# A change to a kernel

A Trainium2 kernel in raw Bass for eight cores. Each change is traced through the code before it is run; then its result is given, and at the end why.

## The inputs

From the reference program:

~~~python
kernel_name = 'mk_recurrent_d1_jaxref_2048_3093e5'
def setup_inputs(seed: int = 0):
    np.random.seed(seed)
    _w = jnp.asarray
    def _L0_attn_setup():
        import jax, jax.numpy as jnp
        import numpy as np
        D_MODEL = 2048
        N_STATE = 256
        RANK = 64
        LEVELS = int(np.log2(N_STATE))
        B, S = (4, 4096)
        def _apply_butterfly(state, A_factors):
            b, s, n = state.shape
            x = state.reshape((b, s) + (2,) * LEVELS)
            for lvl in range(LEVELS):
                ax = 2 + lvl
                x = jnp.moveaxis(jnp.tensordot(x, A_factors[lvl], axes=[[ax], [0]]), -1, ax)
            return x.reshape(b, s, n)
        key = jax.random.key(seed)
        ks = jax.random.split(key, 7)
        u = jax.random.normal(ks[0], (B, S, D_MODEL), dtype=jnp.float32)
        A_factors = jax.random.normal(ks[1], (LEVELS, 2, 2), dtype=jnp.float32)
        A_factors = A_factors / jnp.linalg.norm(A_factors, axis=-1, keepdims=True)
        W_b_rank = jax.random.normal(ks[2], (D_MODEL, RANK), dtype=jnp.float32) * (1.0 / np.sqrt(D_MODEL))
        W_b_state = jax.random.normal(ks[3], (RANK, N_STATE), dtype=jnp.float32) * (1.0 / np.sqrt(RANK))
        W_c_rank = jax.random.normal(ks[4], (N_STATE, RANK), dtype=jnp.float32) * (1.0 / np.sqrt(N_STATE))
        W_c_model = jax.random.normal(ks[5], (RANK, D_MODEL), dtype=jnp.float32) * (1.0 / np.sqrt(RANK))
        D_vec = jax.random.normal(ks[6], (D_MODEL,), dtype=jnp.float32) * 0.02
        return {'u': u, 'A_factors': A_factors, 'W_b_rank': W_b_rank, 'W_b_state': W_b_state, 'W_c_rank': W_c_rank, 'W_c_model': W_c_model, 'D_vec': D_vec}
    _L0_attn_in = _L0_attn_setup()
    def _L0_ffn_setup():
        import jax, jax.numpy as jnp
        import numpy as np
        QMAX = 127.0
        QMIN = -128.0
        key = jax.random.key(seed)
        k1, k2, k3 = jax.random.split(key, 3)
        B, N, D, O = (4, 4096, 2048, 2048)
        x = jax.random.normal(k1, (B, N, D), dtype=jnp.float32)
        weight = jax.random.normal(k2, (O, D), dtype=jnp.float32)
        bias = jax.random.normal(k3, (O,), dtype=jnp.float32)
        return {'x': x, 'weight': weight, 'bias': bias}
    _L0_ffn_in = _L0_ffn_setup()
    _d = {
        "L0_attn_u": _L0_attn_in["u"],
        "L0_attn_A_factors": _L0_attn_in["A_factors"],
        "L0_attn_W_b_rank": _L0_attn_in["W_b_rank"],
        "L0_attn_W_b_state": _L0_attn_in["W_b_state"],
        "L0_attn_W_c_rank": _L0_attn_in["W_c_rank"],
        "L0_attn_W_c_model": _L0_attn_in["W_c_model"],
        "L0_attn_D_vec": _L0_attn_in["D_vec"],
        "L0_ffn_weight": _L0_ffn_in["weight"],
        "L0_ffn_bias": _L0_ffn_in["bias"],
    }
    _x0 = _d["L0_attn_u"]
    _d["L0_attn_u"] = jax.random.normal(jax.random.fold_in(jax.random.key(seed), 1), (8, 4096, 2048), dtype=_x0.dtype)
    del _x0
    return _d
~~~

## The kernel

This version passes the check below.

~~~python
import numpy as np
import concourse.bass as bass
import concourse.mybir as mybir
from concourse.bass_utils import run_bass_kernel_spmd
from contextlib import ExitStack
F32 = mybir.dt.float32
F16 = mybir.dt.float16
ALU = mybir.AluOpType
AX = mybir.AxisListType
ACT = mybir.ActivationFunctionType
C = 32
NT = 16
D = 2048
EPS = 1e-5
M32 = float(1.5 * 2.0 ** 23)
M16 = 1536.0
NU = 6
NX = 4
SR = 8
NS = 4
NM, VS, QM, PW, RP, XS, A2 = 0, 1, 2, 3, 5, 7, 8
def ring(i, n):
    return 16 * (i // n + 1)
def build():
    nc = bass.Bass("TRN2", target_bir_lowering=False,
                   detect_race_conditions=False)
    u_h = nc.dram_tensor("u", [C * 128, D], F32, kind="ExternalInput").ap()
    A_h = nc.dram_tensor("A", [8, 2, 2], F32, kind="ExternalInput").ap()
    wbr_h = nc.dram_tensor("Wbr", [D, 64], F32, kind="ExternalInput").ap()
    wbs_h = nc.dram_tensor("Wbs", [64, 256], F32, kind="ExternalInput").ap()
    wcr_h = nc.dram_tensor("Wcr", [256, 64], F32, kind="ExternalInput").ap()
    wcm_h = nc.dram_tensor("Wcm", [64, D], F32, kind="ExternalInput").ap()
    dv_h = nc.dram_tensor("Dv", [D], F32, kind="ExternalInput").ap()
    wff_h = nc.dram_tensor("Wff", [D, D], F32, kind="ExternalInput").ap()
    bias_h = nc.dram_tensor("bias", [D], F32, kind="ExternalInput").ap()
    out_h = nc.dram_tensor("out", [C * 128, D], F32, kind="ExternalOutput").ap()
    with ExitStack() as es:
        sb = lambda n, s, dt=F32: es.enter_context(nc.sbuf_tensor(n, s, dt))
        pes = ExitStack()
        stg = [pes.enter_context(nc.sbuf_tensor(f"stg{i}", [128, D], F32)) for i in range(NS)]
        wq = pes.enter_context(nc.sbuf_tensor("wq", [128, 2, D], F16))
        pes.close()
        y16 = sb("y16", [128, 2, D], F16)
        zs = sb("zs", [128, 2, D], F16)
        xn = sb("xn", [128, 2, D], F16)
        uB5 = sb("ub5", [128, D])
        uB4 = sb("ub4", [128, D])
        ub = [sb(f"ub{i}", [128, D]) for i in range(4)] + [uB4, uB5]
        wT = sb("wT", [128, NT, D], F16)
        drep = sb("drep", [128, D], F16)
        brep = sb("brep", [128, D], F16)
        q32 = sb("q32", [128, D])
        v16 = sb("v16", [128, 2, D], F16)
        xT = sb("xT", [128, NX, NT, 128], F16)
        wbr16 = sb("wbr16", [128, NT, 64], F16)
        wcm16 = sb("wcm16", [128, D], F16)
        z2sb = sb("z2sb", [128, 2, 128], F16)
        stats = sb("stats", [128, SR, 16])
        wstat = sb("wstat", [128, NT, 4])
        exn = sb("exn", [128, 2])
        cst = sb("cst", [128, 1])
        ones32 = sb("ones32", [128, 128])
        ones16 = sb("ones16", [1, 128], F16)
        ident = sb("ident", [128, 128])
        ident16 = sb("ident16", [128, 128], F16)
        abuf = sb("abuf", [1, 32])
        arep = sb("arep", [64, 32])
        wbsA = sb("wbsA", [64, 256])
        wbsB = sb("wbsB", [64, 256])
        wbsT = sb("wbsT", [128, 2, 64])
        wcrS = sb("wcrS", [128, 2, 64])
        wsmT = sb("wsmT", [64, 128])
        wbrS = sb("wbrS", [128, NT, 64])
        ffnps = es.enter_context(nc.psum_tensor("ffnps", [128, D], F32))
        pps = ExitStack()
        tps = pps.enter_context(nc.psum_tensor("tps", [128, 2, NT, 128], F16))
        pps.close()
        zps = es.enter_context(nc.psum_tensor("zps", [128, D], F32))
        sem = lambda n: es.enter_context(nc.semaphore(n))
        ab_ld = sem("ab_ld")
        sm_ld = sem("sm_ld")
        wbr_ld = sem("wbr_ld")
        wcm_ld = sem("wcm_ld")
        row_ld = sem("row_ld")
        w_ld = [sem(f"w_ld{i}") for i in range(NS)]
        u_ld = [sem(f"u_ld{i}") for i in range(NU)]
        x_tr = [sem(f"x_tr{i}") for i in range(NX)]
        o_st = [sem(f"o_st{i}") for i in range(NU)]
        o_last = sem("o_last")
        d_cst = sem("d_cst")
        d_bf = sem("d_bf")
        d_ws = sem("d_ws")
        d_wd = sem("d_wd")
        d_we = sem("d_we")
        d_qm = sem("d_qm")
        d_pw = sem("d_pw")
        d_sc = sem("d_sc")
        d_v = sem("d_v")
        d_rnd = sem("d_rnd")
        d_t = sem("d_t")
        d_s = sem("d_s")
        d_y = sem("d_y")
        d_sg = sem("d_sg")
        d_out = sem("d_out")
        a_pre = sem("a_pre")
        a_wbr = sem("a_wbr")
        a_wq = sem("a_wq")
        a_we = sem("a_we")
        a_sum = sem("a_sum")
        a_sq = sem("a_sq")
        a_xn = sem("a_xn")
        a_z2 = sem("a_z2")
        a_zs = sem("a_zs")
        a_silu = sem("a_silu")
        p_pre = sem("p_pre")
        p_wt = sem("p_wt")
        p_z2 = sem("p_z2")
        p_z3 = sem("p_z3")
        p_ffn = sem("p_ffn")
        g_iota = sem("g_iota")
        g_pow = sem("g_pow")
        block = es.enter_context(nc.Block())
        st = lambda c, k, n=1: stats[:, c % SR, k:k + n]
        L = C - 1
        PARTS = [(0, 1024), (1024, 1536), (1536, 2048)]
        ycount = lambda c, h: 2 * c + h + 1 if c >= 2 else 2 * h + c + 1
        ybank = lambda c, h: h if c >= 2 else c
        zcount = lambda c, h: 4 * (c // 2) + 2 * h + c % 2 + 1
        @block.sync
        def _(sync):
            def uload(c):
                if c >= NU:
                    sync.wait_ge(o_st[c % NU], ring(c - NU, NU))
                sync.dma_start(out=ub[c % NU][:],
                               in_=u_h[c * 128:(c + 1) * 128, :]).then_inc(u_ld[c % NU], 16)
            def transpose(c):
                sync.wait_ge(d_v, c + 1)
                if c >= NX:
                    sync.wait_ge(p_ffn, ycount(c - NX, 1))
                sync.dma_start_transpose(out=xT[:, c % NX, :, :],
                                         in_=v16[:, c % 2, :]).then_inc(x_tr[c % NX], 16)
            sync.wait_ge(w_ld[0], 16)
            uload(0)
            uload(1)
            sync.dma_start(out=ub[3][0:64, :], in_=wcm_h).then_inc(wcm_ld, 16)
            uload(2)
            transpose(0)
            transpose(1)
            sync.wait_ge(a_pre, 6)
            uload(3)
            sync.wait_ge(a_wq, NT)
            sync.wait_ge(p_wt, NT)
            uload(4)
            transpose(2)
            transpose(3)
            uload(5)
            transpose(4)
            uload(6)
            transpose(5)
            uload(7)
            for a in range(4, C - 2, 2):
                if a + 4 < C:
                    uload(a + 4)
                transpose(a + 2)
                transpose(a + 3)
                if a + 5 < C:
                    uload(a + 5)
            for k, (lo, hi) in enumerate(PARTS):
                sync.wait_ge(d_out, L + k + 1)
                sync.dma_start(out=out_h[L * 128:C * 128, lo:hi],
                               in_=ub[L % NU][:, lo:hi]).then_inc(o_last, 16)
            for i in range(NU - 1):
                sync.wait_ge(o_st[(L - NU + 1 + i) % NU], ring(L - NU + 1 + i, NU))
            sync.wait_ge(o_last, 48)
        @block.scalar
        def _(scalar):
            scalar.preload_act_table(ACT.Silu)
            scalar.dma_start(out=abuf[:], in_=A_h.rearrange("a b c -> (a b c)").rearrange(
                "(a b) -> a b", a=1)).then_inc(ab_ld, 16)
            scalar.dma_start(out=wbsA[:], in_=wbs_h).then_inc(sm_ld, 16)
            scalar.dma_start(out=wcrS[:], in_=wcr_h.rearrange("(j p) n -> p j n", p=128)
                             ).then_inc(sm_ld, 16)
            scalar.dma_start(out=wbrS[:], in_=wbr_h.rearrange("(t p) n -> p t n", p=128)
                             ).then_inc(wbr_ld, 16)
            def evict(done, dst, src):
                scalar.wait_ge(p_pre, done)
                scalar.activation(out=dst, in_=src, func=ACT.Identity).then_inc(a_pre, 1)
            def quant(oc):
                scalar.wait_ge(d_ws, 3 * oc + 3)
                if oc >= 2:
                    scalar.wait_ge(p_wt, oc - 1)
                scalar.activation(out=wq[:, oc % 2, :], in_=stg[oc % NS][:], func=ACT.Identity,
                                  scale=wstat[:, oc, 2:3], bias=cst[:, 0:1]).then_inc(a_wq, 1)
            def wevict(oc):
                scalar.wait_ge(p_wt, oc + 1)
                scalar.activation(out=wT[:, 8:16, oc * 128:(oc + 1) * 128],
                                  in_=tps[:, oc % 2, 8:16, :],
                                  func=ACT.Identity).then_inc(a_we, 1)
            def msum(c):
                scalar.wait_ge(u_ld[c % NU], ring(c, NU))
                if c >= 1:
                    scalar.wait_ge(d_qm, c)
                if c >= SR:
                    scalar.wait_ge(d_y, 2 * (c - SR) + 2)
                scalar.activation(out=q32[:], in_=ub[c % NU][:], func=ACT.Identity,
                                  scale=-1.0 / D, accum_out=st(c, NM)).then_inc(a_sum, 1)
            def msquare(c):
                scalar.wait_ge(a_sum, c + 1)
                scalar.activation(out=q32[:], in_=ub[c % NU][:], func=ACT.Square,
                                  bias=st(c, NM), accum_out=st(c, VS)).then_inc(a_sq, 1)
            def moments(c):
                msum(c)
                msquare(c)
            def xnorm(c):
                scalar.wait_ge(d_v, c + 1)
                if c >= 2:
                    scalar.wait_ge(d_s, c - 1)
                scalar.activation(out=xn[:, c % 2, :], in_=v16[:, c % 2, :], func=ACT.Identity,
                                  scale=st(c, XS)).then_inc(a_xn, 1)
            def z2evict(p):
                scalar.wait_ge(p_z2, 2 * p + 2)
                if p >= 2:
                    scalar.wait_ge(p_z3, 4 * (p - 2) + 4)
                scalar.activation(out=z2sb[:, p % 2, :], in_=zps[:, 0:128] if p else ffnps[:, 1024:1152],
                                  func=ACT.Identity).then_inc(a_z2, 1)
            def zevict(c, h):
                if c >= 2:
                    scalar.wait_ge(d_out, c - 1)
                scalar.wait_ge(p_z3, zcount(c, h))
                scalar.activation(out=zs[:, c % 2, h * 1024:(h + 1) * 1024],
                                  in_=zps[:, (c % 2) * 1024:(c % 2 + 1) * 1024], func=ACT.Identity,
                                  scale=st(c, XS)).then_inc(a_zs, 1)
            def silu(c):
                scalar.wait_ge(d_y, ycount(c, 1))
                scalar.activation(out=y16[:, c % 2, :], in_=y16[:, c % 2, :],
                                  func=ACT.Silu).then_inc(a_silu, 1)
            evict(1, arep[:], ffnps[0:64, 0:32])
            evict(2, drep[:], zps[:])
            evict(3, brep[:], ffnps[:])
            evict(4, wbsT[:], ffnps[:, 0:128].rearrange("p (a b) -> p a b", a=2))
            evict(5, wsmT[:], ffnps[0:64, 512:640])
            scalar.wait_ge(d_cst, 7)
            SUM = {2: 0, 4: 1, 8: 2, 11: 3}
            for oc in range(NT):
                if oc in SUM:
                    msum(SUM[oc])
                if oc - 1 in SUM:
                    msquare(SUM[oc - 1])
                quant(oc)
                if oc >= 1:
                    wevict(oc - 1)
                if oc == 5:
                    evict(6, wcm16[:], ffnps[:])
                if oc == 7:
                    scalar.wait_ge(wbr_ld, 16)
                    scalar.activation(out=wbr16[:], in_=wbrS[:], func=ACT.Identity).then_inc(a_wbr, 1)
                if oc == 10:
                    z2evict(0)
            wevict(NT - 1)
            xnorm(0)
            xnorm(1)
            zevict(0, 0)
            zevict(1, 0)
            moments(4)
            zevict(0, 1)
            zevict(1, 1)
            silu(0)
            z2evict(1)
            xnorm(2)
            moments(5)
            silu(1)
            xnorm(3)
            for a in range(2, C, 2):
                zevict(a, 0)
                if a > 2:
                    silu(a - 1)
                if a > 2 and a + 3 < C:
                    moments(a + 3)
                zevict(a + 1, 0)
                if a > 2 and a + 4 < C:
                    moments(a + 4)
                zevict(a, 1)
                silu(a)
                zevict(a + 1, 1)
                if a == 2:
                    moments(a + 4)
                if a + 2 < C:
                    xnorm(a + 2)
                    z2evict(a // 2 + 1)
                    xnorm(a + 3)
            for k, (lo, hi) in enumerate(PARTS):
                scalar.wait_ge(d_y, 2 * L + k + 1)
                scalar.activation(out=y16[:, L % 2, lo:hi], in_=y16[:, L % 2, lo:hi],
                                  func=ACT.Silu).then_inc(a_silu, 1)
        @block.vector
        def _(vector):
            vector.memset(exn[:], -0.5).then_inc(d_cst, 1)
            vector.memset(ones32[:], 1.0).then_inc(d_cst, 1)
            vector.memset(ones16[:], 1.0).then_inc(d_cst, 1)
            vector.memset(cst[:, 0:1], M16).then_inc(d_cst, 1)
            vector.wait_ge(g_iota, 1)
            vector.tensor_single_scalar(out=ident[:], in_=ident[:], scalar=0.0,
                                        op=ALU.is_equal).then_inc(d_cst, 1)
            vector.wait_ge(d_cst, 5)
            vector.tensor_copy(out=ident16[:], in_=ident[:]).then_inc(d_cst, 1)
            vector.engine_nop().then_inc(d_cst, 1)
            vector.wait_ge(a_pre, 1)
            vector.wait_ge(sm_ld, 32)
            cur, nxt = wbsA, wbsB
            for lvl in range(8):
                s = 2 ** (7 - lvl)
                vsrc = cur.ap().rearrange("p (nb two s) -> p nb two s", two=2, s=s)
                vdst = nxt.ap().rearrange("p (nb two s) -> p nb two s", two=2, s=s)
                for j in range(2):
                    vector.tensor_scalar(out=vdst[:, :, j, :], in0=vsrc[:, :, 1, :],
                                         scalar1=arep[:, 4 * lvl + 2 + j:4 * lvl + 3 + j],
                                         scalar2=None, op0=ALU.mult).then_inc(d_bf, 1)
                for j in range(2):
                    vector.wait_ge(d_bf, 4 * lvl + 1 + j)
                    vector.scalar_tensor_tensor(out=vdst[:, :, j, :], in0=vsrc[:, :, 0, :],
                                                scalar=arep[:, 4 * lvl + j:4 * lvl + j + 1],
                                                in1=vdst[:, :, j, :], op0=ALU.mult,
                                                op1=ALU.add).then_inc(d_bf, 1)
                vector.wait_ge(d_bf, 4 * lvl + 4)
                cur, nxt = nxt, cur
            def wscale(oc):
                vector.wait_ge(w_ld[oc % NS], ring(oc, NS))
                vector.reduce_max(out=wstat[:, oc, 0:1], in_=stg[oc % NS][:], axis=AX.X,
                                  apply_absolute_value=True).then_inc(d_ws, 1)
                vector.wait_ge(d_ws, 3 * oc + 1)
                vector.tensor_scalar(out=wstat[:, oc, 1:2], in0=wstat[:, oc, 0:1], scalar1=1e-8,
                                     scalar2=1.0 / 127.0, op0=ALU.max,
                                     op1=ALU.mult).then_inc(d_ws, 1)
                vector.wait_ge(d_ws, 3 * oc + 2)
                vector.reciprocal(out=wstat[:, oc, 2:3], in_=wstat[:, oc, 1:2]).then_inc(d_ws, 1)
            def wback(oc):
                vector.wait_ge(a_wq, oc + 1)
                vector.tensor_scalar(out=wq[:, oc % 2, :], in0=wq[:, oc % 2, :], scalar1=M16,
                                     scalar2=wstat[:, oc, 1:2], op0=ALU.subtract,
                                     op1=ALU.mult).then_inc(d_wd, 1)
            def wevict(oc):
                vector.wait_ge(p_wt, oc + 1)
                vector.tensor_copy(out=wT[:, 0:8, oc * 128:(oc + 1) * 128],
                                   in_=tps[:, oc % 2, 0:8, :]).then_inc(d_we, 1)
            def rowmax(c):
                vector.wait_ge(a_sq, c + 1)
                vector.reduce_max(out=st(c, QM), in_=q32[:], axis=AX.X).then_inc(d_qm, 1)
                vector.tensor_scalar(out=st(c, PW), in0=st(c, VS), scalar1=127.0 * 127.0 / D,
                                     scalar2=127.0 * 127.0 * EPS, op0=ALU.mult,
                                     op1=ALU.add).then_inc(d_pw, 1)
                vector.wait_ge(d_qm, c + 1)
                vector.wait_ge(d_pw, 2 * c + 1)
                vector.scalar_tensor_tensor(out=st(c, PW + 1), in0=st(c, PW), scalar=1e-24,
                                            in1=st(c, QM), op0=ALU.mult,
                                            op1=ALU.max).then_inc(d_pw, 1)
            def scaled(c):
                vector.wait_ge(g_pow, c + 1)
                vector.tensor_scalar(out=st(c, XS), in0=st(c, PW + 1), scalar1=st(c, RP + 1),
                                     scalar2=st(c, RP), op0=ALU.mult,
                                     op1=ALU.mult).then_inc(d_sc, 1)
                vector.tensor_scalar(out=st(c, A2), in0=st(c, RP + 1), scalar1=127.0,
                                     scalar2=None, op0=ALU.mult).then_inc(d_sc, 1)
                if c >= 2:
                    vector.wait_ge(x_tr[(c - 2) % NX], ring(c - 2, NX))
                    vector.wait_ge(a_xn, c - 1)
                vector.wait_ge(d_sc, 2 * c + 2)
                vector.tensor_scalar(out=v16[:, c % 2, :], in0=ub[c % NU][:], scalar1=st(c, NM),
                                     scalar2=st(c, A2), op0=ALU.add,
                                     op1=ALU.mult).then_inc(d_v, 1)
            def rnd(c):
                vector.wait_ge(p_z2, 2 * (c // 2) + 2)
                sl = xT[:, c % NX, :, :].rearrange("p a b -> p (a b)")
                vector.tensor_scalar(out=sl, in0=sl, scalar1=M32, scalar2=M32, op0=ALU.add,
                                     op1=ALU.subtract).then_inc(d_rnd, 1)
            def yhalf(c, h):
                b = ybank(c, h)
                vector.wait_ge(p_ffn, ycount(c, h))
                if c == 0:
                    vector.wait_ge(a_wq, NT)
                vector.scalar_tensor_tensor(out=y16[:, c % 2, h * 1024:(h + 1) * 1024],
                                            in0=ffnps[:, b * 1024:(b + 1) * 1024],
                                            scalar=st(c, XS),
                                            in1=brep[:, h * 1024:(h + 1) * 1024],
                                            op0=ALU.mult, op1=ALU.add).then_inc(d_y, 1)
            def dterm(c):
                vector.wait_ge(a_xn, c + 1)
                vector.tensor_mul(out=xn[:, c % 2, :], in0=xn[:, c % 2, :],
                                  in1=drep[:]).then_inc(d_t, 1)
            def ssum(c):
                vector.wait_ge(d_t, c + 1)
                vector.wait_ge(a_zs, zcount(c, 1))
                vector.tensor_add(out=zs[:, c % 2, :], in0=zs[:, c % 2, :],
                                  in1=xn[:, c % 2, :]).then_inc(d_s, 1)
            def gate(c):
                vector.wait_ge(a_silu, c + 1)
                vector.wait_ge(d_s, c + 1)
                vector.tensor_mul(out=zs[:, c % 2, :], in0=zs[:, c % 2, :],
                                  in1=y16[:, c % 2, :]).then_inc(d_sg, 1)
                vector.wait_ge(d_sg, c + 1)
                vector.tensor_add(out=ub[c % NU][:], in0=zs[:, c % 2, :],
                                  in1=ub[c % NU][:]).then_inc(d_out, 1)
            for oc in range(NT):
                wscale(oc)
                if oc >= 1:
                    wback(oc - 1)
                if oc >= 2:
                    wevict(oc - 2)
                if oc == 4:
                    rowmax(0)
                if oc == 5:
                    scaled(0)
                if oc == 6:
                    rowmax(1)
                if oc == 7:
                    scaled(1)
                if oc == 10:
                    rowmax(2)
                if oc == 11:
                    rnd(0)
                    rnd(1)
            wback(NT - 1)
            yhalf(0, 0)
            wevict(NT - 2)
            wevict(NT - 1)
            rowmax(3)
            scaled(2)
            yhalf(1, 0)
            scaled(3)
            dterm(0)
            dterm(1)
            yhalf(0, 1)
            rowmax(4)
            ssum(0)
            ssum(1)
            rnd(2)
            rnd(3)
            scaled(4)
            yhalf(1, 1)
            gate(0)
            rowmax(5)
            gate(1)
            scaled(5)
            for a in range(2, C, 2):
                b = a + 1
                if a > 2:
                    yhalf(a - 1, 1)
                    if a + 2 < C:
                        scaled(a + 2)
                    gate(a - 1)
                yhalf(a, 0)
                if a > 2 and b + 2 < C:
                    rowmax(b + 2)
                dterm(a)
                if a > 2 and b + 2 < C:
                    scaled(b + 2)
                yhalf(a, 1)
                ssum(a)
                dterm(b)
                gate(a)
                yhalf(b, 0)
                if a + 2 < C:
                    rnd(a + 2)
                    rnd(b + 2)
                ssum(b)
                if a + 4 < C:
                    rowmax(a + 4)
            for k, (lo, hi) in enumerate(PARTS):
                if k >= 1:
                    vector.wait_ge(p_ffn, 2 * L + k + 1)
                    vector.scalar_tensor_tensor(out=y16[:, L % 2, lo:hi], in0=ffnps[:, lo:hi],
                                                scalar=st(L, XS), in1=brep[:, lo:hi],
                                                op0=ALU.mult, op1=ALU.add).then_inc(d_y, 1)
                vector.wait_ge(a_silu, L + k + 1)
                vector.wait_ge(d_s, C)
                vector.tensor_mul(out=zs[:, L % 2, lo:hi], in0=zs[:, L % 2, lo:hi],
                                  in1=y16[:, L % 2, lo:hi]).then_inc(d_sg, 1)
                vector.wait_ge(d_sg, L + k + 1)
                vector.tensor_add(out=ub[L % NU][:, lo:hi], in0=zs[:, L % 2, lo:hi],
                                  in1=ub[L % NU][:, lo:hi]).then_inc(d_out, 1)
        @block.tensor
        def _(tensor):
            tensor.wait_ge(ab_ld, 16)
            tensor.wait_ge(d_cst, 7)
            tensor.matmul(ffnps[0:64, 0:32], ones32[0:1, 0:64], abuf[:],
                          start=True, stop=True).then_inc(p_pre, 1)
            tensor.wait_ge(row_ld, 32)
            for og in range(4):
                mm = tensor.matmul(zps[:, og * 512:(og + 1) * 512], ones16[:],
                                   drep[0:1, og * 512:(og + 1) * 512], start=True, stop=True)
                if og == 3:
                    mm.then_inc(p_pre, 1)
            tensor.wait_ge(a_pre, 1)
            for og in range(4):
                mm = tensor.matmul(ffnps[:, og * 512:(og + 1) * 512], ones16[:],
                                   brep[0:1, og * 512:(og + 1) * 512], start=True, stop=True)
                if og == 3:
                    mm.then_inc(p_pre, 1)
            tensor.wait_ge(d_bf, 32)
            tensor.wait_ge(a_pre, 3)
            tensor.transpose(ffnps[0:128, 0:64], wbsA[:, 0:128], ident[0:64, 0:64])
            tensor.transpose(ffnps[0:128, 64:128], wbsA[:, 128:256],
                             ident[0:64, 0:64]).then_inc(p_pre, 1)
            tensor.wait_ge(a_pre, 4)
            for k in range(2):
                col = 512 + 64 * k
                tensor.matmul(ffnps[0:64, col:col + 64], wcrS[:, 0, :], wbsT[:, 0, :],
                              start=True, stop=False)
                mm = tensor.matmul(ffnps[0:64, col:col + 64], wcrS[:, 1, :], wbsT[:, 1, :],
                                   start=False, stop=True)
                if k == 1:
                    mm.then_inc(p_pre, 1)
            def wtile(oc):
                tensor.wait_ge(d_wd, oc + 1)
                if oc >= 2:
                    tensor.wait_ge(d_we, oc - 1)
                    tensor.wait_ge(a_we, oc - 1)
                for t in range(NT):
                    mm = tensor.transpose(tps[:, oc % 2, t, :], wq[:, oc % 2, t * 128:(t + 1) * 128],
                                          ident16[:])
                    if t == NT - 1:
                        mm.then_inc(p_wt, 1)
            def z2(p):
                for c in (2 * p, 2 * p + 1):
                    tensor.wait_ge(x_tr[c % NX], ring(c, NX))
                if p >= 1:
                    tensor.wait_ge(a_zs, 4 * (p - 1) + 4)
                for t in range(NT):
                    for k in range(2):
                        h = 64 * k
                        mm = tensor.matmul(zps[h:h + 64, 0:128] if p else ffnps[h:h + 64, 1024:1152],
                                           wbr16[:, t, :], xT[:, (2 * p + k) % NX, t, :],
                                           start=(t == 0), stop=(t == NT - 1))
                        if t == NT - 1:
                            mm.then_inc(p_z2, 1)
            def z3(p, h):
                if h == 0:
                    tensor.wait_ge(a_z2, p + 1)
                    if p >= 1:
                        tensor.wait_ge(a_zs, 4 * (p - 1) + 4)
                else:
                    tensor.wait_ge(a_zs, 4 * p + 2)
                for j in range(2):
                    og = 2 * h + j
                    for k in range(2):
                        r = 64 * k
                        mm = tensor.matmul(zps[:, (2 * k + j) * 512:(2 * k + j + 1) * 512],
                                           z2sb[r:r + 64, p % 2, :],
                                           wcm16[r:r + 64, og * 512:(og + 1) * 512],
                                           start=True, stop=True)
                        if j == 1:
                            mm.then_inc(p_z3, 1)
            def ffn(c, h, t0=0, t1=NT):
                if t0 == 0:
                    tensor.wait_ge(d_rnd, c + 1)
                    if c >= 2:
                        tensor.wait_ge(d_y, ycount(c - 1, h) if c >= 3 else h + 3)
                    elif h == 1:
                        tensor.wait_ge(d_y, c + 1)
                b = ybank(c, h)
                for t in range(t0, t1):
                    for k in range(2):
                        mm = tensor.matmul(ffnps[:, (2 * b + k) * 512:(2 * b + k + 1) * 512],
                                           xT[:, c % NX, t, :],
                                           wT[:, t, (2 * h + k) * 512:(2 * h + k + 1) * 512],
                                           start=(t == 0), stop=(t == NT - 1))
                        if t == NT - 1 and k == 1:
                            mm.then_inc(p_ffn, 1)
            wtile(0)
            wtile(1)
            wtile(2)
            tensor.wait_ge(a_pre, 5)
            tensor.wait_ge(wcm_ld, 16)
            for og in range(4):
                mm = tensor.matmul(ffnps[:, og * 512:(og + 1) * 512], wsmT[:],
                                   ub[3][0:64, og * 512:(og + 1) * 512], start=True, stop=True)
                if og == 3:
                    mm.then_inc(p_pre, 1)
            for oc in range(3, 10):
                wtile(oc)
            tensor.wait_ge(a_wbr, 1)
            tensor.wait_ge(a_pre, 6)
            z2(0)
            wtile(10)
            tensor.wait_ge(d_we, 8)
            tensor.wait_ge(a_we, 8)
            ffn(0, 0, 0, 5)
            wtile(11)
            ffn(0, 0, 5, 11)
            wtile(12)
            ffn(0, 0, 11, 16)
            wtile(13)
            tensor.wait_ge(a_z2, 1)
            ffn(1, 0, 0, 5)
            wtile(14)
            ffn(1, 0, 5, 10)
            wtile(15)
            ffn(1, 0, 10, 16)
            tensor.wait_ge(d_we, NT)
            tensor.wait_ge(a_we, NT)
            z3(0, 0)
            ffn(0, 1)
            z3(0, 1)
            ffn(1, 1, 0, 8)
            z2(1)
            ffn(1, 1, 8, 16)
            for p in range(1, C // 2):
                a, b = 2 * p, 2 * p + 1
                z3(p, 0)
                ffn(a, 0)
                ffn(a, 1)
                z3(p, 1)
                ffn(b, 0)
                if b + 1 < C:
                    z2(p + 1)
                    ffn(b, 1)
            tensor.wait_ge(d_y, 2 * (L - 1) + 2)
            for og in (2, 3):
                for t in range(NT):
                    mm = tensor.matmul(ffnps[:, og * 512:(og + 1) * 512], xT[:, L % NX, t, :],
                                       wT[:, t, og * 512:(og + 1) * 512],
                                       start=(t == 0), stop=(t == NT - 1))
                    if t == NT - 1:
                        mm.then_inc(p_ffn, 1)
        @block.gpsimd
        def _(gpsimd):
            gpsimd.iota(ident[:], pattern=[[1, 128]], base=0, channel_multiplier=-1,
                        allow_small_or_imprecise_dtypes=True).then_inc(g_iota, 1)
            def wload(oc):
                if oc >= NS:
                    gpsimd.wait_ge(a_wq, oc - NS + 1)
                gpsimd.dma_start(out=stg[oc % NS][:],
                                 in_=wff_h[oc * 128:(oc + 1) * 128, :]).then_inc(w_ld[oc % NS], 16)
            gpsimd.dma_start(out=drep[0:1, :], in_=dv_h.rearrange("(a b) -> a b", a=1)
                             ).then_inc(row_ld, 16)
            gpsimd.dma_start(out=brep[0:1, :], in_=bias_h.rearrange("(a b) -> a b", a=1)
                             ).then_inc(row_ld, 16)
            gpsimd.wait_ge(sm_ld, 32)
            wload(0)
            wload(1)
            wload(2)
            wload(3)
            def power(c):
                gpsimd.wait_ge(d_pw, 2 * c + 2)
                gpsimd.tensor_tensor(out=st(c, RP, 2), in0=st(c, PW, 2), in1=exn[:],
                                     op=ALU.pow).then_inc(g_pow, 1)
            def store(c):
                gpsimd.wait_ge(d_out, c + 1)
                gpsimd.dma_start(out=out_h[c * 128:(c + 1) * 128, :],
                                 in_=ub[c % NU][:]).then_inc(o_st[c % NU], 16)
            gpsimd.wait_ge(d_cst, 7)
            for oc in range(NS, NT):
                wload(oc)
                if oc == 7:
                    power(0)
                if oc == 9:
                    power(1)
                if oc == 14:
                    power(2)
            power(3)
            power(4)
            store(0)
            power(5)
            for a in range(2, C, 2):
                store(a - 1)
                if a > 2 and a + 3 < C:
                    power(a + 3)
                store(a)
                if a + 4 < C:
                    power(a + 4)
    return nc
_CACHED = None
def _get_nc():
    global _CACHED
    if _CACHED is None:
        _CACHED = build()
    return _CACHED
def kernel(L0_attn_u, L0_attn_A_factors, L0_attn_W_b_rank, L0_attn_W_b_state,
           L0_attn_W_c_rank, L0_attn_W_c_model, L0_attn_D_vec, L0_ffn_weight,
           L0_ffn_bias):
    nc = _get_nc()
    f = lambda a: np.ascontiguousarray(np.asarray(a), dtype=np.float32)
    base = {
        "A": f(L0_attn_A_factors), "Wbr": f(L0_attn_W_b_rank),
        "Wbs": f(L0_attn_W_b_state), "Wcr": f(L0_attn_W_c_rank),
        "Wcm": f(L0_attn_W_c_model), "Dv": f(L0_attn_D_vec),
        "Wff": f(L0_ffn_weight), "bias": f(L0_ffn_bias),
    }
    u = f(L0_attn_u)
    in_maps = [dict(base, u=np.ascontiguousarray(u[i])) for i in range(8)]
    res = run_bass_kernel_spmd(nc, in_maps, core_ids=list(range(8)))
    return np.stack([np.asarray(res.results[i]["out"], dtype=np.float32)
                     for i in range(8)], axis=0)
~~~

## The check

Each version is built for the chip and then run in the instruction-level simulator with its race detector on. The run must end, and the outputs must be finite and agree with the reference within bounds. A version can fail by a data race, a semaphore race, a deadlock, NaN or inf, wrong values, a read of memory that it has not written, or a refusal by the build. The simulator fills memory that was never written with NaN and refuses most reads of bytes that still belong to an earlier tile.

## Change 1, to the kernel above

~~~diff
--- before.py
+++ after.py
@@ -193,8 +193,9 @@
                                   scale=wstat[:, oc, 2:3], bias=cst[:, 0:1]).then_inc(a_wq, 1)
             def wevict(oc):
                 scalar.wait_ge(p_wt, oc + 1)
-                scalar.activation(out=wT[:, 8:16, oc * 128:(oc + 1) * 128],
-                                  in_=tps[:, oc % 2, 8:16, :],
+                t = 8 if oc % 2 == 0 else 0
+                scalar.activation(out=wT[:, t:16, oc * 128:(oc + 1) * 128],
+                                  in_=tps[:, oc % 2, t:16, :],
                                   func=ACT.Identity).then_inc(a_we, 1)
             def msum(c):
                 scalar.wait_ge(u_ld[c % NU], ring(c, NU))
@@ -403,7 +404,7 @@
                 wscale(oc)
                 if oc >= 1:
                     wback(oc - 1)
-                if oc >= 2:
+                if oc >= 2 and oc % 2 == 0:
                     wevict(oc - 2)
                 if oc == 4:
                     rowmax(0)
@@ -421,7 +422,6 @@
             wback(NT - 1)
             yhalf(0, 0)
             wevict(NT - 2)
-            wevict(NT - 1)
             rowmax(3)
             scaled(2)
             yhalf(1, 0)
@@ -512,7 +512,7 @@
             def wtile(oc):
                 tensor.wait_ge(d_wd, oc + 1)
                 if oc >= 2:
-                    tensor.wait_ge(d_we, oc - 1)
+                    tensor.wait_ge(d_we, oc // 2)
                     tensor.wait_ge(a_we, oc - 1)
                 for t in range(NT):
                     mm = tensor.transpose(tps[:, oc % 2, t, :], wq[:, oc % 2, t * 128:(t + 1) * 128],
@@ -581,7 +581,7 @@
             tensor.wait_ge(a_pre, 6)
             z2(0)
             wtile(10)
-            tensor.wait_ge(d_we, 8)
+            tensor.wait_ge(d_we, 4)
             tensor.wait_ge(a_we, 8)
             ffn(0, 0, 0, 5)
             wtile(11)
@@ -595,7 +595,7 @@
             ffn(1, 0, 5, 10)
             wtile(15)
             ffn(1, 0, 10, 16)
-            tensor.wait_ge(d_we, NT)
+            tensor.wait_ge(d_we, NT // 2)
             tensor.wait_ge(a_we, NT)
             z3(0, 0)
             ffn(0, 1)
~~~

### Trace

1. Hunks in diff order.
 - Scalar `wevict(oc)`: start row `t` is 8 for even oc and 0 for odd oc. It touches `wT[:, t:16, ...]`, `tps[:, oc % 2, t:16, :]`, and `p_wt`/`a_we`.
 - Vector weight loop: `wevict(oc - 2)` runs only for even oc. It touches `wT[:, 0:8, ...]` and `d_we`.
 - Vector tail: `wevict(NT - 1)` is removed.
 - `wtile`: the `d_we` wait goes from `oc - 1` to `oc // 2`.
 - Before `ffn(0, 0, 0, 5)`: the `d_we` wait goes from 8 to 4.
 - Before `z3(0, 0)`: the `d_we` wait goes from 16 to 8.

2. Coverage of `wT`. For odd oc, Scalar calls `wevict(oc - 1)` for oc = 1..15 and then `wevict(NT - 1)`, so columns 0..15 are all visited. Odd columns 1, 3, ..., 15 get rows 0:16 from Scalar. Even columns get rows 8:16 from Scalar. On Vector the loop hits oc = 2, 4, ..., 14, evicting 0, 2, ..., 12; oc = 15 is skipped, so column 13 is left to Scalar. The tail line `wevict(NT - 2)` evicts 14. The Vector set is {0, 2, ..., 14}, eight increments of `d_we`. Every one of the 16 x 16 blocks has exactly one writer.

3. Banks. `ffnps` is 128 x 2048 fp32, 8 KiB per partition, so four banks (0-3). `tps` holds 2 x 16 x 128 fp16 = 8 KiB: slot 0 is banks 4 and 5, slot 1 is banks 6 and 7, with eight t rows (8 x 128 x 2 = 2048 bytes) filling one bank. For even oc, Vector reads bank 4 and Scalar bank 5. For odd oc, Scalar alone reads banks 6 and 7. Could a Scalar and a Vector read meet in one bank? Vector never touches slot 1 of `tps` any more, and in slot 0 the halves are different banks, so no.

4. Is the wider activation legal? It reads 16 x 128 = 2048 fp16 elements over two banks, within the 4K PSUM free size in the Trainium skill's ScalarE page. `evict(2, drep[:], zps[:])` already reads four banks in one instruction. The output is an SBUF fp16 slice of the same [128, 16, 128] shape. Identity from fp16 through fp32 to fp16 keeps the values.

5. `wtile(oc)` overwriting slot oc % 2. It must follow all evictions of oc-2.
 - oc = 2: `d_we >= 1` means column 0 by Vector, `a_we >= 1` column 0 by Scalar. Both halves are free.
 - oc = 3: `a_we >= 2` means Scalar has finished columns 0 and 1, and column 1 is Scalar's in full. `d_we >= 1` adds nothing needed.
 - oc = 10: `d_we >= 5` means columns 0, 2, 4, 6, 8; `a_we >= 9` means columns 0..8.
 - oc = 15: `d_we >= 7`, `a_we >= 14` means Scalar finished column 13.
 Increments ride on the reading instructions themselves, and each semaphore has one incrementing engine, so a count names a fixed set of evictions. No other increment can satisfy these waits early.

6. Readers of `wT`. `ffn(0, 0)` and `ffn(1, 0)` read columns 0..1023, that is oc 0..7. `d_we >= 4` means columns 0, 2, 4, 6; `a_we >= 8` means Scalar columns 0..7, including the full odd ones. All 16 rows are in place. The first h = 1 reader, `ffn(0, 1)`, follows `d_we >= NT // 2` = 8 and `a_we >= 16`: everything is written. `z3(0, 0)`, which writes `zps` over banks 4-7, sits behind the same two waits, so the last `tps` readers (Vector 14, Scalar 14 and 15) are done.

7. Could a wait now be unreachable? The `d_we` total is 8 and the largest wait is 8.
 - oc = 12: `wtile(12)` needs `d_we >= 6`, column 10, evicted in Vector iteration 12, which needs `p_wt >= 11`. `wtile(10)` supplies that earlier. It also needs `d_wd >= 13`, from `wback(12)` in iteration 13, after that eviction.
 - Iteration 11: `rnd(0)` waits `p_z2 >= 2`. `z2(0)` follows `wtile(9)`, which needs `d_we >= 4` (iteration 8) and `d_wd >= 10` (iteration 10). Both precede it.
 - oc = 14: needs `d_we >= 7`, column 12 from iteration 14, with `p_wt >= 13` available.
 - oc = 15: needs `d_wd >= 16` from `wback(NT - 1)` and `a_we >= 14` from Scalar iteration 14, whose `p_wt >= 14` is met by `wtile(13)`.
 - Tail: Vector `yhalf(0, 0)` waits `p_ffn >= 1`, given after `wtile(12)`, and `a_wq >= 16`. Scalar's `quant(15)` needs `p_wt >= 14`. Then `wevict(14)` needs `p_wt >= 15`, from `wtile(14)`, which has no dependence on that eviction. `d_we` reaches 8 before Vector gets to `yhalf(1, 0)`.
 No cycle appears.

8. Removed waits. Vector no longer waits for even counts of `p_wt`, including 16. Did a later Vector write lean on that? The scoped buffers close before later allocations, so y16, zs, xn, ub5 and ub4 overlay stg0, stg1, stg2, stg3 and wq if the space is reused in order.
 - `yhalf(0, 0)` writes y16 after `a_wq >= 16`, so quant reads of stg0 are finished. It was ahead of the removed call in any case.
 - `dterm(0)` writes xn after `a_xn >= 1`, and Scalar's `xnorm(0)` itself follows `wevict(NT - 1)` with `p_wt >= 16`.
 - ub4 over wq is loaded by sync after `a_wq >= NT` and `p_wt >= NT`, untouched.
 - `wback(oc)` overwrites wq in place behind `a_wq >= oc + 1`, and `quant(oc)` waits `p_wt >= oc - 1` before refilling the slot.
 Nothing depended on the removed wait.

9. Vector neighbours. With the odd evictions gone, iteration 15 goes from `wback(14)` to the tail's `wback(15)`; the latter reads `wstat[:, 15, 1:2]`, covered by `vector.wait_ge(d_ws, 3 * oc + 2)` in `wscale(15)`. After `wevict(14)` comes `rowmax(3)`, which starts on `a_sq >= 4` and carries its own `d_qm` and `d_pw` waits for its intermediates. Its inputs are not those of the removed copy.

10. Early use of the aliased banks. `wtile(0)` and `wtile(1)` write banks 4-7 with no `d_we` wait. The earlier reader is `evict(2, drep[:], zps[:])`, and Tensor already executed `tensor.wait_ge(a_pre, 3)` before them. This is unaffected.

11. Weighing. The riskiest new access is Scalar's read of rows 0:8 of slot 1 for odd oc, against the transposes of oc + 2 into the same banks. `tensor.wait_ge(a_we, oc - 1)` closes it. The rescaled `d_we` counts match the even-only evictions at every use, and each `wT` block keeps one writer before its reader. The forecast is a pass.

Verdict before the run: it passes the check (chance of passing: 96 in 100).

### Result

The version passed the check. It also gave the right result on a Trainium2 chip.

## Why change 1 passed

A near version failed with a data race:

~~~text
PsumBankConflict: PSUM bank conflict (core 0): DVE READ(tps) and the earlier Activation READ(tps) both use PSUM bank 4, partitions 0-31, and nothing orders them: the earlier instruction is Activation instruction #12 and engine DVE is only synchronized with Activation instructions through #11.
Prior Instruction I-236 : ACT Activation out=[dt.float16@wT_set+8192:[[32768, 128], [2048, 12], [1, 128]]] in=[dt.float16@tps_set+512:[[4096, 128], [1, 1536]], 0, 1, 0] func=ActivationFunctionType.Identity  update:S[a_we]++1
Current Instruction I-984 : DVE TensorCopy out=[dt.float16@wT_set:[[32768, 128], [2048, 4], [1, 128]]] in=[dt.float16@tps_set:[[4096, 128], [1, 512]]]  update:S[d_we]++1
~~~

From that version to this one:

~~~diff
--- before.py
+++ after.py
@@ -194,6 +194,7 @@
             def wevict(oc):
                 scalar.wait_ge(p_wt, oc + 1)
-                scalar.activation(out=wT[:, 4:16, oc * 128:(oc + 1) * 128],
-                                  in_=tps[:, oc % 2, 4:16, :],
+                t = 8 if oc % 2 == 0 else 0
+                scalar.activation(out=wT[:, t:16, oc * 128:(oc + 1) * 128],
+                                  in_=tps[:, oc % 2, t:16, :],
                                   func=ACT.Identity).then_inc(a_we, 1)
             def msum(c):
@@ -341,6 +342,6 @@
             def wevict(oc):
                 vector.wait_ge(p_wt, oc + 1)
-                vector.tensor_copy(out=wT[:, 0:4, oc * 128:(oc + 1) * 128],
-                                   in_=tps[:, oc % 2, 0:4, :]).then_inc(d_we, 1)
+                vector.tensor_copy(out=wT[:, 0:8, oc * 128:(oc + 1) * 128],
+                                   in_=tps[:, oc % 2, 0:8, :]).then_inc(d_we, 1)
             def rowmax(c):
                 vector.wait_ge(a_sq, c + 1)
@@ -404,5 +405,5 @@
                 if oc >= 1:
                     wback(oc - 1)
-                if oc >= 2:
+                if oc >= 2 and oc % 2 == 0:
                     wevict(oc - 2)
                 if oc == 4:
@@ -422,5 +423,4 @@
             yhalf(0, 0)
             wevict(NT - 2)
-            wevict(NT - 1)
             rowmax(3)
             scaled(2)
@@ -513,5 +513,5 @@
                 tensor.wait_ge(d_wd, oc + 1)
                 if oc >= 2:
-                    tensor.wait_ge(d_we, oc - 1)
+                    tensor.wait_ge(d_we, oc // 2)
                     tensor.wait_ge(a_we, oc - 1)
                 for t in range(NT):
@@ -582,5 +582,5 @@
             z2(0)
             wtile(10)
-            tensor.wait_ge(d_we, 8)
+            tensor.wait_ge(d_we, 4)
             tensor.wait_ge(a_we, 8)
             ffn(0, 0, 0, 5)
@@ -596,5 +596,5 @@
             wtile(15)
             ffn(1, 0, 10, 16)
-            tensor.wait_ge(d_we, NT)
+            tensor.wait_ge(d_we, NT // 2)
             tensor.wait_ge(a_we, NT)
             z3(0, 0)
~~~

The easiest place to break is slot 0 of `tps`, where Scalar and Vector both wait only on `p_wt` and so may read at the same time. Nothing orders the two copies. Safety comes from the split at row 8: eight rows of 128 fp16 values are 2048 bytes, exactly one PSUM bank. For even columns Scalar's `t = 8` keeps it in bank 5 and Vector's `0:8` keeps it in bank 4. For odd columns Scalar takes all 16 rows of slot 1 and Vector no longer touches it.

The near version split at row 4. Its message shows Activation reading `tps_set+512`, 12 rows, and DVE reading `tps_set`, 4 rows, both in column 0. Four rows are 1024 bytes, so both reads touch bank 4, at disjoint addresses, with nothing between them. The rule, from the Trainium skill's page on PSUM, is that two engines must not access one bank and quadrant at once, even for two reads; the message applies it to `bank 4, partitions 0-31`.

The other risk is reuse by the transposes. `tensor.wait_ge(a_we, oc - 1)` covers every column, and `tensor.wait_ge(d_we, oc // 2)` counts exactly the even columns Vector still copies; the total is 8, the largest wait is 8.

The trace in hindsight. The forecast was right and rests on the real cause: step 3 decided it by computing that eight rows fill one 2048-byte bank, so the two readers sit in banks 4 and 5, and step 5 closed the reuse of the slots by transposes. One slip, in step 2: "For odd oc, Scalar calls `wevict(oc - 1)`"; the code calls it for every oc from 1 to 15, as the range given there says. The counts of steps 5 to 7 recompute correctly. The pass settles the deadlock question of step 7 in the simulator, and the chip's right result agrees. Steps 3 and 8 rest on the order in which addresses are given out, which is not printed: the near version's message confirms that `tps` begins in bank 4, and step 8 states its overlay only as a condition.

To carry over. When a PSUM eviction is divided between ScalarE and VectorE with no wait between the two copies, convert the split row to bytes and check that it falls on a 2 KiB bank boundary; then recount each engine's semaphore for the columns it still copies.
